# Vision transformer layer with cosine attention features and top-two expert feed-forward

A Trainium2 kernel in raw Bass, and a series of changes to it. Each change is traced through the code, then its result is given.

The kernel embeds image patches in five token tiles, normalises them, runs attention on cosine features, and routes each token to two of eight experts. The expert weights arrive as 64 pieces through seven `stage` slots: the scalar engine copies each piece's high part into `hi_w` and raises `hi_done`, and the pool or vector engine subtracts it into `lo_w` with `take_rest`, which frees the slot for SP. The expert phase is a step loop, three steps per chunk, in which PE, scalar and vector engines pass data through `act`, `hid`, `hh` and `hl` under `gu_done`, `act_ready`, `hid_ready`, `hidT_done` and `hidT_ready`. The pool scatters token rows from `xs` to `slot_x` for the overflow chunks and adds each chunk's result into `out`. Semaphore counts alone order the engines and the DMAs against one another.

## The inputs

The reference program's inputs, by name, type and shape:

~~~text
x: float32 [64, 4, 96, 96]
L0_tok_ln1_g: float32 [4096]
L0_tok_ln1_b: float32 [4096]
L0_tok_W_proj: float32 [4096, 192]
L0_tok_b_proj: float32 [192]
L0_tok_ln2_g: float32 [192]
L0_tok_ln2_b: float32 [192]
L0_attn_theta: float32 [96]
L0_attn_W_combine: float32 [192, 96]
L0_ffn_router_w: float32 [8, 192]
L0_ffn_Wg: float32 [8, 768, 192]
L0_ffn_Wu: float32 [8, 768, 192]
L0_ffn_Wd: float32 [8, 192, 768]
~~~

## The kernel

This version passes the check below. Parts that the changes do not touch are left out, as marked.

~~~python
import math
from contextlib import ExitStack
import concourse.bass as bass
from concourse import mybir
def vit_tower(nc, x, ln1_g, ln1_b, w_proj, b_proj, ln2_g, ln2_b, theta, w_comb, router,
              w_exp, out, slot_x):
    f32 = mybir.dt.float32
    f16 = mybir.dt.float16
    bf16 = mybir.dt.bfloat16
    i32 = mybir.dt.int32
    u32 = mybir.dt.uint32
    ALU = mybir.AluOpType
    ACT = mybir.ActivationFunctionType
    AX = mybir.AxisListType.X
    TILES, P, KT, TOKX = x.shape
    TOK = TOKX - 1
    ONE_Q = TOK // 32 * 32
    D = w_proj.shape[1]
    D2 = D - P
    KD = KT * P
    SEQ = 9
    IMGS = TOK // SEQ
    SPARE = 128
    NTOK = out.shape[0] - SPARE
    LAST = NTOK - (TILES - 1) * TOK
    Q = theta.shape[0]
    HEADS = 12
    DK = Q // HEADS
    HB = 4
    HA = HEADS // HB
    DX = DK + 1
    E, _, EW = w_exp.shape
    HID = 768
    W2 = 2 * HID
    BLK = 256
    STEPS = HID // BLK
    HT = BLK // P
    CHUNK = P
    MORE = (2 * NTOK - 1) // CHUNK
    CHUNKS = E + MORE
    ROW = D + (P - D2) + 2
    NP = 8
    PW = EW // NP
    STAGES = 7
    GROUPS = [(0, 3), (3, 5)]
    GN = 3
    POOL_FIRST = 52
    VEC_TILES = (1, 2, 4)
    EPS = 1e-5
    BIG = 512.0
    MAGIC = 1.5 * 2.0 ** 23
    TURN = 2 * math.pi
    ROOT_SEED = float(0x5F1FFFF9)
    ROOT = ((0.703952253, 0.703952253 * 2.38924456), (0.50000016, 1.50000048))
    EARLY = 4
    YB = 4
    PB = 4
    VEC_PIECES = tuple(range(52, 64))
    VEC_STEPS = (8, 9, 11, 12, 14, 15, 16, 17, 18, 19, 20)
    def on_pool(n):
        return n not in VEC_PIECES
    def splits_of(n, pool):
        return sum(on_pool(i) == pool for i in range(n + 1))
    def splits(n):
        return splits_of(n, on_pool(n))
    def spread(ap, dim, n):
        shape = list(ap.shape)
        shape[dim] = n
        return ap.broadcast_to(shape)
    ctx = ExitStack()
    with ctx:
        def sb(name, shape, dt=f32):
            return ctx.enter_context(nc.sbuf_tensor(name, shape, dt))
        def sem(name):
            return ctx.enter_context(nc.semaphore(name))
# ... lines 76 to 84 left out
        GS = 4
        NG = KT // GS
# ... lines 87 to 144 left out
        QP = TILES * HEADS * 32
        QT = GN * HA * TOK
        XN = 2 * GN * TOK
        LATER = 4 * ROW + 3 * CHUNK + 6 * BLK + YB * D
        SHARED = max(QP + QT + XN, LATER)
# ... lines 150 to 153 left out
        PRB = HB * HA * TOK
# ... lines 155 to 158 left out
        pick_one = yy[ONE_Q:TOKX, 0, 0, 0:TOK]
        pvT = sb("pvT", [P, 2, HA, TOK])
        rden = sb("rden", [P, HEADS])
        o = sb("o", [P, GN, Q])
        oT = sb("oT", [Q, GN, TOK])
        xs = sb("xs", [P, TILES, 2, ROW])
        top = sb("top", [P, TILES, 8])
        logit = sb("logit", [P, TILES, E])
        topi = sb("topi", [P, TILES, 8], u32)
        gexp = sb("gexp", [P, TILES])
        wsel = sb("wsel", [P, 3, TILES])
        hot = sb("hot", [P, 2, TILES, E])
        either = sb("either", [P, TILES + 1, E], bf16)
        place = sb("place", [P, TILES + 1, E])
        val = sb("val", [P, TILES, E])
        slot_val = sb("slot_val", [P, TILES, E])
        full = sb("full", [P, E])
        HALF = E // 2
        cum = sb("cum", [P, 2, HALF + E])
# ... lines 178 to 208 left out
        PARTS = 2 * D
# ... lines 210 to 213 left out
        def picks(c):
            return picks3[:, c % PB] if c % PB < 3 else picks1
        BANK = 512
        ps = ctx.enter_context(nc.psum_tensor("ps", [P, 8 * BANK], f32))
        def pcol(b, off, n, rows=P):
            return ps[0:rows, b * BANK + off:b * BANK + off + n]
        Y_BANKS = (3, 6)
        GROUP_AT = (0, 2 * BANK)
        SPARE_AT = (BANK + 256, 2 * BANK + 456)
        XN_AT = ((3 * BANK, 4 * BANK), (5 * BANK, 5 * BANK + 2 * TOK))
        TURN_BANK = (7, 0, 1, 3, 2)
        HOME = (0, 1, 7, 2, 7)
        def group_of(t):
            return 0 if t < GROUPS[0][1] else 1
        def logit_at(t):
            return (3 if t < GROUPS[0][1] else 5) * BANK + BANK - TILES * E + t * E
        def emb_at(t):
            g = group_of(t)
            return GROUP_AT[g] + (t - GROUPS[g][0]) * 256
        def ssq_at(t):
            return (7 if t < GROUPS[0][1] else 2) * BANK + 500 + t
        def in_group(g, off, n, rows):
            return ps[0:rows, GROUP_AT[g] + off:GROUP_AT[g] + off + n]
        def in_bank(g, off, width, n):
            return ps[0:TOK, GROUP_AT[g]:GROUP_AT[g] + n * 256].rearrange("p (t c) -> p t c", c=256)[:, :, off:off + width]
        def scratch(g, n, off=0):
            return ps[0:TOK, SPARE_AT[g] + off:SPARE_AT[g] + off + n]
# ... lines 241 to 282 left out
        h1_kept = sem("h1_kept")
        xn_ready = sem("xn_ready")
        xs_ready = sem("xs_ready")
        parts_high = sem("parts_high")
        parts_ready = sem("parts_ready")
        picks_ready = sem("picks_ready")
        xnT_done = sem("xnT_done")
        xnT_ready = sem("xnT_ready")
        logits_done = sem("logits_done")
        gexp_ready = sem("gexp_ready")
        hot_ready = sem("hot_ready")
        share_ready = sem("share_ready")
        either_ready = sem("either_ready")
        ranks_done = sem("ranks_done")
        place_ready = sem("place_ready")
        meta_ready = sem("meta_ready")
        meta_read = sem("meta_read")
        word_ready = sem("word_ready")
        scattered = sem("scattered")
# ... lines 302 to 317 left out
        N_CONSTS = 7 * 16
        KC = KT // 4
        NSTEP = CHUNKS * STEPS
        def vec_ssq(t):
            return t in VEC_TILES
        def tiles_before(t):
            return sum(vec_ssq(i) == vec_ssq(t) for i in range(t))
# ... lines 325 to 337 left out
        def wait_rows(eng, c):
            d = c - E
            eng.wait_ge(xc_in[d % 4], 16 * (d // 4 + 1))
        def take_rest(eng, ops, n):
            e, j = divmod(n, NP)
            to = 2 * e * EW + j * PW
            eng.wait_ge(hi_done, n + 1)
            ops.tensor_tensor(lo_w[:, to + EW:to + EW + PW], stage[:, n % STAGES, :], hi_w[:, to:to + PW],
                              ALU.subtract).then_inc(split_pool if on_pool(n) else split_vec, 1)
        block = ctx.enter_context(nc.Block())
        @block.sync
        def _(sp):
            def load_pieces(n0, n1):
                for n in range(n0, n1):
                    e, j = divmod(n, NP)
                    k = n % STAGES
                    if n >= STAGES:
                        sp.wait_ge(split_pool if on_pool(n - STAGES) else split_vec, splits(n - STAGES))
                    sp.dma_start(stage[:, k, :], w_exp[e, :, j * PW:(j + 1) * PW]).then_inc(stage_in[k], 16)
            sp.dma_start(gcol[:, :], ln1_g).then_inc(gain_in, 16)
            wsrc = w_proj.rearrange("(p k) d -> p k d", p=P)
            for j in range(4):
                ks = slice(j * KC, (j + 1) * KC)
                sp.dma_start(wraw[:, ks, :], wsrc[:, ks, :]).then_inc(w_in[j], 16)
                sp.dma_start(xbuf[:, 0, ks, :], x[0, :, ks, :]).then_inc(x0_in[j], 16)
            sp.dma_start(bcol[:, :], ln1_b).then_inc(bias_in, 16)
            sp.dma_start(xbuf[:, 1], x[1]).then_inc(x_in[1], 16)
            for dst, src in ((theta_b, theta), (ln2g_b, ln2_g), (ln2b_b, ln2_b), (bproj_b, b_proj)):
                sp.dma_start(dst[:, :], spread(src.rearrange("(o n) -> o n", o=1), 0, P)).then_inc(consts_in, 16)
            sp.dma_start(wcomb[:, :], w_comb).then_inc(consts_in, 16)
            sp.dma_start(rt1[:, :], router[0:P, :]).then_inc(consts_in, 16)
            sp.dma_start(rt2[:, :], router[P:D, :]).then_inc(consts_in, 16)
            load_pieces(0, 2 * STAGES + 2)
            sp.wait_ge(blank_ready, 1)
            sp.dma_start(slot_x[E * CHUNK:CHUNKS * CHUNK, :].rearrange("(p k) w -> p k w", k=MORE), blanks).then_inc(blank_out, 16)
            sp.dma_start(out[NTOK:NTOK + SPARE, :], blanks[0:SPARE, 0, 0:D]).then_inc(blank_out, 16)
            load_pieces(2 * STAGES + 2, 50)
            sp.wait_ge(h1_kept, len(GROUPS))
            for a, n, rows in ((0, TILES - 1, TOK), (TILES - 1, 1, LAST)):
                sp.dma_start(out[a * TOK:a * TOK + n * rows, :].rearrange("(t p) d -> p t d", p=rows),
                             h1[0:rows, a:a + n, :]).then_inc(out_base, 16)
            load_pieces(50, NP * E)
            sp.wait_ge(scattered, 16 * 2 * TILES)
            for c in range(E, CHUNKS):
                d = c - E
                if d >= 4:
                    sp.wait_ge(y_out[(c - 4) % YB], 16 * ((c - 4) // YB + 1))
                sp.dma_start(xc[:, d % 4, :], slot_x[c * CHUNK:(c + 1) * CHUNK, :]).then_inc(xc_in[d % 4], 16)
            for j in range(YB):
                sp.wait_ge(y_out[j], 16 * (CHUNKS // YB))
        @block.gpsimd
        def _(pool):
            steps = [0]
            def link(ins):
                steps[0] += 1
                ins.then_inc(pchain, 1)
                pool.wait_ge(pchain, steps[0])
# ... lines 395 to 418 left out
            def square_adds(t):
# ... lines 420 to 424 left out
                g.tensor_tensor(acc[:, 0:2], acc[:, 0:2], acc[:, 2:4], ALU.add).then_inc(ssq_ready_pool, 1)
            def rests(n0, n1):
                for n in range(n0, n1):
                    if on_pool(n):
                        take_rest(pool, g, n)
            def low_parts(gr):
                t0, t1 = GROUPS[gr]
                pool.wait_ge(parts_high, gr + 1)
                g.tensor_tensor(parts[0:TOK, t0:t1, D:P + P], xs[0:TOK, t0:t1, 0, P:D], parts[0:TOK, t0:t1, P:D], ALU.subtract)
                g.tensor_tensor(parts[0:TOK, t0:t1, P + P:], xs[0:TOK, t0:t1, 0, 0:P], parts[0:TOK, t0:t1, 0:P],
                                ALU.subtract).then_inc(parts_ready, 1)
            square_adds(0)
            g.memset(blanks[:, :, :], 0.0)
            pool.wait_ge(pool_iota, 1)
            link(g.tensor_scalar(eighth[:, :], validi[:, 0:1], MORE / CHUNK, 0.5 * MORE / CHUNK - 0.5, ALU.mult, ALU.add))
            link(g.tensor_scalar(eighth[:, :], eighth[:, :], MAGIC, None, ALU.add))
            link(g.tensor_scalar(eighth[:, :], eighth[:, :], MAGIC, -float(CHUNK), ALU.subtract, ALU.mult))
            g.tensor_scalar(blanks[:, :, ROW - 2].bitcast(i32), spare_no[:, :], eighth[:, 0:1], None, ALU.add).then_inc(blank_ready, 1)
            rests(0, 9)
            square_adds(3)
            for t in range(TILES):
                for k in range(2):
                    g.iota(xs[:, t, k, ROW - 2:ROW - 1].bitcast(i32), pattern=[[0, 1]], base=t * TOK, channel_multiplier=1)
            rests(9, 36)
            low_parts(0)
            rests(36, 39)
            low_parts(1)
            rests(39, 43)
            pool.wait_ge(place_ready, 1)
            g.tensor_tensor(meta[0:TOK, :, :, 0], spread(row_no[0:TOK, :].rearrange("p (t o) -> p t o", o=1), 2, E),
                            place[0:TOK, 0:TILES, :], ALU.subtract)
            pool.wait_ge(share_ready, 1)
            link(g.tensor_tensor(wsel[0:TOK, 1, :], wsel[0:TOK, 0, :], gexp[0:TOK, :], ALU.mult))
            for k in range(2):
                last = g.tensor_tensor(wboth[0:TOK, k], hot[0:TOK, k], spread(wsel[0:TOK, k, :].rearrange("p (t o) -> p t o", o=1), 2, E), ALU.mult)
            link(last)
            link(g.tensor_tensor(wboth[0:TOK, 2], wboth[0:TOK, 0], wboth[0:TOK, 1], ALU.add))
            link(g.tensor_copy(meta[0:TOK, :, :, 1], wboth[0:TOK, 2]))
            link(g.tensor_tensor(wboth[0:TOK, 0], wboth[0:TOK, 2], meta[0:TOK, :, :, 1], ALU.subtract))
            g.tensor_scalar(meta[0:TOK, :, :, 2], wboth[0:TOK, 0], 4096.0, None, ALU.mult).then_inc(meta_ready, 1)
            rests(43, POOL_FIRST)
            def over(w):
                return spread(w.rearrange("p (o e) -> p o e", o=1), 1, TILES)
            link(g.tensor_scalar(full[:, :], place[:, TILES, :], 1.0 / CHUNK, -1.0 / CHUNK - 0.5 + 0.5 / CHUNK, ALU.mult, ALU.add))
            link(g.tensor_scalar(full[:, :], full[:, :], MAGIC, None, ALU.add))
            more, ends = cum[:, 0, HALF:], cum[:, 1, HALF:]
            link(g.tensor_scalar(base[:, :], full[:, :], MAGIC, 0.0, ALU.subtract, ALU.max))
            link(g.tensor_copy(more, base[:, :]))
            link(g.tensor_tensor(ends, more, cum[:, 0, HALF - 1:HALF - 1 + E], ALU.add))
            link(g.tensor_tensor(more, ends, cum[:, 1, HALF - 2:HALF - 2 + E], ALU.add))
            link(g.tensor_tensor(ends, more, cum[:, 0, HALF - 4:HALF - 4 + E], ALU.add))
            g.tensor_tensor(cmp[:, :, :], c_iota[:, :, :], spread(cum[:, 1:2, HALF:], 1, MORE), ALU.subtract)
            link(g.tensor_tensor(base[:, :], ends, base[:, :], ALU.subtract))
            g.tensor_scalar(cmp[:, :, :], cmp[:, :, :], 0.0, None, ALU.is_ge)
            link(g.tensor_scalar(base[:, :], base[:, :], float(CHUNK), None, ALU.mult))
# ... lines 480 to 502 left out
            link(last)
            def scatter_rows(n0, n1):
                for n in range(n0, n1):
                    t, k = divmod(n, 2)
                    rows = TOK if t < TILES - 1 else LAST
                    pool.indirect_dma_start(
                        out=slot_x, out_offset=bass.IndirectOffsetOnAxis(ap=posi[0:rows, k, t:t + 1], axis=0),
                        in_=xs[0:rows, t, k, :], in_offset=None).then_inc(scattered, 16)
            def add_out(c):
                pool.wait_ge(y_ready, c + 1)
                if c < E:
                    rows = slot_row[:, c:c + 1]
                else:
                    wait_rows(pool, c)
                    rows = xc[:, (c - E) % 4, ROW - 2:ROW - 1].bitcast(u32)
                if c:
                    pool.wait_ge(y_out[(c - 1) % YB], 16 * ((c - 1) // YB + 1))
                pool.indirect_dma_start(
                    out=out, out_offset=bass.IndirectOffsetOnAxis(ap=rows, axis=0),
                    in_=yc[:, c % YB, :], in_offset=None, compute_op=ALU.add).then_inc(y_out[c % YB], 16)
            pool.wait_ge(blank_out, 32)
            pool.wait_ge(xs_ready, len(GROUPS))
            pool.wait_ge(out_base, 32)
            scatter_rows(0, 6)
            add_out(0)
            scatter_rows(6, 9)
            add_out(1)
            scatter_rows(9, 10)
            for c in range(2, CHUNKS):
                add_out(c)
        @block.scalar
        def _(sc):
            a = nc.scalar
            def squares(t, j0, j1):
                for j in range(j0, j1):
                    wait_x(sc, t, j * GS // KC)
                    if j == 0 and t >= 2:
                        sc.wait_ge(ssq_done, t - 1)
                    if j > 2:
# ... lines 542 to 545 left out
                    a.activation(dst, xbuf[:, t % 2, j * GS:(j + 1) * GS, 0:TOK], ACT.Square).then_inc(sq_ready, 1)
            def high_parts(n0, n1):
                for n in range(n0, n1):
                    e, j = divmod(n, NP)
                    to = 2 * e * EW + j * PW
                    if n == NP * 2:
                        sc.wait_ge(csum_ready, 1)
                    if n == NP * (EARLY - 1):
                        sc.wait_ge(blank_out, 32)
                    if n == NP * EARLY:
                        sc.wait_ge(tok_done, TILES)
                        sc.wait_ge(ssq_done, TILES)
                        sc.wait_ge(vec_consts, 1)
                    sc.wait_ge(stage_in[n % STAGES], 16 * (n // STAGES + 1))
                    a.copy(hi_w[:, to:to + PW], stage[:, n % STAGES, :]).then_inc(hi_done, 1)
# ... lines 561 to 564 left out
            def cosine(n, dst, left, turned):
                sc.wait_ge(left_ready, n + 1)
                a.activation(turned, left, ACT.Abs).then_inc(abs_ready, 1)
                sc.wait_ge(abs_ready, n + 1)
                a.activation(dst, turned, ACT.Sin, bias=halfpi[0:TOK, 0:1], scale=-TURN).then_inc(cos_ready, 1)
            def cosine_of(gr):
                t0, t1 = GROUPS[gr]
                near = in_bank(gr, 0, Q, t1 - t0)
                cosine(gr + 1, near, in_bank(gr, Q, Q, t1 - t0), near)
# ... lines 574 to 578 left out
            def load_table(kind):
                a.activation(preload[:, :], halfpi[:, :], kind)
            def attend(t):
# ... lines 582 to 584 left out
                a.activation(probs[0:TOK, t % 2].rearrange("p b a t -> p b (a t)"),
                             ps[0:TOK, 3 * BANK:7 * BANK].rearrange("p (b n) -> p b n", b=HB)[:, :, 0:HA * TOK],
                             ACT.Exp, scale=DK ** -0.5).then_inc(probs_ready, 1)
            def weighed_out(t):
                sc.wait_ge(pv_done, t + 1)
# ... lines 590 to 597 left out
            def keep_h1(g):
                t0, t1 = GROUPS[g]
                sc.wait_ge(xn_ready, g + 1)
                a.copy(h1[0:TOK, t0:t1, :], in_bank(g, 0, D, t1 - t0)).then_inc(h1_kept, 1)
            def rows(g):
                t0, t1 = GROUPS[g]
                n = t1 - t0
                sc.wait_ge(xn_ready, g + 1)
                sc.wait_ge(xnT_done, g + 1)
                if g:
                    sc.wait_ge(logits_done, g)
                for k, (at, rows_k) in enumerate(zip(XN_AT[g], (P, D2))):
                    last = a.copy(xnT[0:rows_k, k, 0:n, :], ps[0:rows_k, at:at + n * TOK].rearrange("p (t c) -> p t c", t=n))
                last.then_inc(xnT_ready, 1)
                a.copy(parts[0:TOK, t0:t1, 0:D], xs[0:TOK, t0:t1, 0, 0:D]).then_inc(parts_high, 1)
            def choice_copy(i):
                g, part_n = divmod(i, 3)
                t0, t1 = GROUPS[g]
                if part_n == 0:
                    a.copy(xs[0:TOK, t0:t1, 1, 0:D], xs[0:TOK, t0:t1, 0, 0:D])
                else:
                    ins = a.copy(xs[0:TOK, t0:t1, 2 - part_n, D:ROW - 2], xs[0:TOK, t0:t1, 0, P:D])
                    if part_n == 2:
                        ins.then_inc(xs_ready, 1)
# ... lines 622 to 624 left out
            for j in range(NG):
                squares(1, j, j + 1)
                if 3 <= j <= 5:
                    high_parts(j - 3, j - 2)
            high_parts(3, 4)
            sc.wait_ge(tok_done, 2)
            a.copy(c1_row, ps[ONE_Q:TOKX, emb_at(0):emb_at(0) + D]).then_inc(c1_ready, 1)
            load_x(3)
            high_parts(4, 5)
            for j in range(NG):
                squares(2, j, j + 1)
                if j in (3, 6):
                    high_parts(4 + j // 3, 5 + j // 3)
            theta_angle = [ps[0:TOK, 4 * BANK + i * Q:4 * BANK + (i + 1) * Q] for i in range(2)]
            cosine(0, ctheta[0:TOK, :], theta_angle[1], theta_angle[0])
            high_parts(7, 10)
            for j in range(NG):
                squares(3, j, j + 1)
                if j >= 2:
                    high_parts(8 + j, 9 + j)
                if j == 3:
                    load_x(4)
            squares(4, 0, 3)
            cosine_of(0)
            for j in range(3, NG):
                squares(4, j, j + 1)
                high_parts(13 + j, 14 + j)
            load_table(ACT.Exp)
            high_parts(21, 22)
            turned(0)
            turned(1)
            turned(2)
            high_parts(22, 24)
            attend(0)
            high_parts(24, 26)
            attend(1)
            weighed_out(0)
            high_parts(26, 27)
            attend(2)
            weighed_out(1)
            load_table(ACT.Sin)
            high_parts(27, 28)
            cosine_of(1)
            weighed_out(2)
            load_table(ACT.Exp)
            turned(3)
            turned(4)
# ... lines 672 to 674 left out
            attend(3)
            high_parts(28, 30)
            attend(4)
            weighed_out(3)
            high_parts(30, 31)
            weighed_out(4)
            high_parts(31, 34)
            outputs(3)
            outputs(4)
            high_parts(34, 38)
            rows(0)
            keep_h1(0)
            high_parts(38, 40)
            for i in range(3):
                choice_copy(i)
            rows(1)
            keep_h1(1)
            for i in range(3, 6):
                choice_copy(i)
            high_parts(40, 44)
            sc.wait_ge(hot_ready, len(GROUPS))
            for t in range(TILES):
                last = a.activation(gexp[0:TOK, t:t + 1], top[0:TOK, t, 0:1], ACT.Exp, bias=top[0:TOK, t, 1:2], scale=-1.0)
            last.then_inc(gexp_ready, 1)
            load_table(ACT.Silu)
            high_parts(44, 46)
            def silu(n):
                sc.wait_ge(gu_done, n + 1)
                if n >= 2:
                    sc.wait_ge(hid_ready, n - 1)
                a.activation(act[:, n % 2, :], pcol(n % 3, 0, BLK), ACT.Silu).then_inc(act_ready, 1)
            def hidden_high(n):
                sc.wait_ge(hidT_done, n + 1)
                a.copy(hh[:, n % 2], pcol(4 + n % 2, 0, BLK).rearrange("p (h t) -> p h t", h=HT)).then_inc(hh_ready, 1)
            def rows_high(c):
                sc.wait_ge(xcT_done, c + 1)
                a.copy(x1h[:, c % 2], pcol(7, 0, 2 * CHUNK).rearrange("p (k t) -> p k t", k=2)).then_inc(xh_ready, 1)
                if c < E:
                    a.copy(x1l[:, c % 2, :], pcol(7, 2 * CHUNK, CHUNK)).then_inc(xcT_ready, 1)
            def finish(c):
                sc.wait_ge(down_done, c + 1)
                if c < E:
                    sc.wait_ge(meta_read, c + 1)
                    w = slot_w[:, 0, c:c + 1]
                else:
                    wait_rows(sc, c)
                    w = xc[:, (c - E) % 4, ROW - 1:ROW]
                if c >= YB:
                    sc.wait_ge(y_out[c % YB], 16 * (c // YB))
                a.activation(yc[:, c % YB, :], pcol(Y_BANKS[c % 2], 0, D), ACT.Copy, scale=w).then_inc(y_ready, 1)
            rows_high(0)
            high = 46
            for n in range(NSTEP):
                c, r = divmod(n, STEPS)
                silu(n)
                if n >= 1:
                    hidden_high(n - 1)
                if r == 1 and c + 1 < CHUNKS:
                    rows_high(c + 1)
                if r == 2 and c:
                    finish(c - 1)
                if high < NP * E:
                    high_parts(high, high + 1)
                    high += 1
            hidden_high(NSTEP - 1)
            finish(CHUNKS - 1)
        @block.vector
        def _(dve):
            v = nc.vector
            steps = [0]
            def link(ins):
                steps[0] += 1
                ins.then_inc(vchain, 1)
                dve.wait_ge(vchain, steps[0])
            def rests(n0, n1):
                for n in range(n0, n1):
                    take_rest(dve, v, n)
            def mark(ins):
                steps[0] += 1
                ins.then_inc(vchain, 1)
            def root(g, step, unit=1.0):
                t0, t1 = GROUPS[g]
                n = t1 - t0
                vv, w = scratch(g, n), scratch(g, n, n)
# ... lines 759 to 774 left out
            def stats(g, src):
                t0, t1 = GROUPS[g]
                for t in range(t0, t1):
                    last = v.bn_stats(bns[0:TOK, t, :], src(t))
# ... lines 779 to 822 left out
            def halve(t):
                wait_added(dve, t, NG - 1)
                v.tensor_tensor(ssq[:, t % 2, 0:2], ssq[:, t % 2, 0:2], ssq[:, t % 2, 2:4], ALU.add).then_inc(ssq_halved, 1)
            def square_add(t, j):
                total = pcol(5, 0, GS * TOK).rearrange("p (k t) -> p k t", k=GS)
                acc = ssq[:, t % 2]
                term = sq[:, ((NG - 1) * t + j) % 2]
                dve.wait_ge(sq_ready, NG * t + j + 1)
                wait_added(dve, t, j - 1)
                ins = v.tensor_tensor(total if j < NG - 1 else acc, acc if j == 1 else total, term, ALU.add)
                ins.then_inc(sq_used_vec, 1)
# ... lines 834 to 845 left out
            link(v.tensor_scalar(whole[0:TOK, 0, :], angle[0], MAGIC, None, ALU.add))
            v.scalar_tensor_tensor(angle[1], whole[0:TOK, 0, :], -MAGIC, angle[0], ALU.add, ALU.subtract).then_inc(left_ready, 1)
            for j in range(1, NG):
                square_add(2, j)
# ... lines 850 to 852 left out
            def front(g):
                t0, t1 = GROUPS[g]
                n = t1 - t0
                dve.wait_ge(tok_done, t1)
                dve.wait_ge(ssq_done, t1)
                nm, msq = (small[0:TOK, i, t0:t1] for i in range(2))
                emb = in_bank(g, 0, D + 1, n)
                own = lambda t, w=D: emb[:, t - t0, 0:w]
                row = lambda w: spread(w[0:TOK, :].rearrange("p (o d) -> p o d", o=1), 1, n)
                rest_of = range(t0 + 1, t1)
                def less_mean(t):
                    return v.scalar_tensor_tensor(own(t), c1[0:TOK, :], small[0:TOK, 0, t:t + 1], own(t), ALU.mult, ALU.add)
                def centred(t):
                    return v.scalar_tensor_tensor(own(t), own(t), mv[0:TOK, t, 0:1], ln2g_b[0:TOK, :], ALU.subtract, ALU.mult)
                link(v.tensor_copy(nm, emb[:, :, D]))
                mark(v.tensor_tensor(msq, emb[:, :, D], nm, ALU.mult))
                less_mean(t0)
                dve.wait_ge(vchain, steps[0])
                mark(v.scalar_tensor_tensor(scratch(g, n), ps[0:TOK, ssq_at(t0):ssq_at(t0) + n], EPS, msq, ALU.add, ALU.subtract))
                less_mean(t0 + 1)
                root(g, 1)
                if n > 2:
                    less_mean(t0 + 2)
                for step in range(2, 8):
                    root(g, step)
                dve.wait_ge(vchain, steps[0])
                for t in range(t0, t1):
                    last = v.scalar_tensor_tensor(own(t), own(t), rs[0:TOK, t:t + 1], c2[0:TOK, :], ALU.mult, ALU.add)
                link(last)
                stats(g, own)
                root(g, 0)
                centred(t0)
                root(g, 1)
                centred(t0 + 1)
                root(g, 2)
                if n > 2:
                    centred(t0 + 2)
                for step in range(3, 8):
                    root(g, step)
                dve.wait_ge(vchain, steps[0])
                for t in range(t0, t1):
                    last = v.scalar_tensor_tensor(h0[0:TOK, t, :], own(t), rs[0:TOK, t:t + 1], ln2b_b[0:TOK, :], ALU.mult, ALU.add)
                link(last)
                stats(g, lambda t: h0[0:TOK, t, :])
                for step in range(8):
                    root(g, step, 1.0 / TURN)
                dve.wait_ge(vchain, steps[0])
                for t in range(t0, t1):
                    last = v.tensor_scalar(own(t, Q), h0[0:TOK, t, 0:Q], mv[0:TOK, t, 0:1], rs[0:TOK, t:t + 1], ALU.subtract, ALU.mult)
                link(last)
                turns, left, near = in_bank(g, 0, Q, n), in_bank(g, Q, Q, n), whole[0:TOK, 0:n, :]
                link(v.tensor_scalar(near, turns, MAGIC, None, ALU.add))
                v.scalar_tensor_tensor(left, near, -MAGIC, turns, ALU.add, ALU.subtract).then_inc(left_ready, 1)
            def queries(g):
                t0, t1 = GROUPS[g]
                emb = in_bank(g, 0, D + 1, t1 - t0)
                own = lambda t, w: emb[:, t - t0, 0:w]
# ... lines 910 to 923 left out
            def normed(g):
                t0, t1 = GROUPS[g]
                n = t1 - t0
                dve.wait_ge(proj_done, g + 1)
                sums = in_bank(g, 0, D, n)
                link(v.tensor_tensor(sums, h0[0:TOK, t0:t1, :], sums, ALU.add))
                stats(g, lambda t: sums[:, t - t0, :])
                for step in range(8):
                    root(g, step)
                dve.wait_ge(vchain, steps[0])
                for t in range(t0, t1):
                    last = v.tensor_scalar(xs[0:TOK, t, 0, 0:D], sums[:, t - t0, :], mv[0:TOK, t, 0:1], rs[0:TOK, t:t + 1],
                                           ALU.subtract, ALU.mult)
                last.then_inc(xn_ready, 1)
            def choose(g):
                t0, t1 = GROUPS[g]
                n = t1 - t0
                dve.wait_ge(logits_done, g + 1)
                link(v.tensor_copy(logit[0:TOK, t0:t1, :], ps[0:TOK, logit_at(t0):logit_at(t0) + n * E].rearrange("p (t e) -> p t e", e=E)))
                for t in range(t0, t1):
                    last = v.max(top[0:TOK, t, :], logit[0:TOK, t, :])
                link(last)
                for t in range(t0, t1):
                    last = v.max_index(topi[0:TOK, t, :], top[0:TOK, t, :], logit[0:TOK, t, :])
                link(last)
                choice = ps[0:TOK, 7 * BANK + 2 * t0:7 * BANK + 2 * t1].rearrange("p (t k) -> p t k", k=2)
                first = ps[0:TOK, 7 * BANK + 2 * TILES + t0 * E:7 * BANK + 2 * TILES + t1 * E].rearrange("p (t e) -> p t e", e=E)
                link(v.tensor_scalar(choice, topi[0:TOK, t0:t1, 0:2], 1.0, None, ALU.add))
                v.tensor_tensor(first, e_valid[0:TOK, t0:t1], spread(choice[:, :, 0:1], 2, E), ALU.is_equal)
                link(v.tensor_tensor(hot[0:TOK, 1, t0:t1], e_valid[0:TOK, t0:t1], spread(choice[:, :, 1:2], 2, E), ALU.is_equal))
                v.tensor_tensor(either[0:TOK, t0:t1, :], first, hot[0:TOK, 1, t0:t1], ALU.add).then_inc(either_ready, 1)
                v.tensor_copy(hot[0:TOK, 0, t0:t1], first).then_inc(hot_ready, 1)
            front(0)
            for j in range(1, 3):
                square_add(4, j)
            queries(0)
            for j in range(3, NG):
                square_add(4, j)
            halve(4)
            front(1)
            weighed(0)
            queries(1)
            weighed(1)
            weighed(2)
            normed(0)
            weighed(3)
            weighed(4)
            normed(1)
            choose(0)
            choose(1)
            def pick(c, val_c):
                if c >= PB:
                    dve.wait_ge(xcT_done, c - PB + 3)
                v.tensor_tensor(picks(c)[0:TOK], spread(slot1[0:TOK, :].rearrange("p (o c) -> p o c", o=1), 1, TILES),
                                spread(val_c, 2, CHUNK), ALU.is_equal).then_inc(picks_ready, 1)
            def shares():
                dve.wait_ge(gexp_ready, 1)
                link(v.tensor_scalar(wsel[0:TOK, 2, :], gexp[0:TOK, :], 1.0, None, ALU.add))
                v.reciprocal(wsel[0:TOK, 0, :], wsel[0:TOK, 2, :]).then_inc(share_ready, 1)
            dve.wait_ge(ranks_done, 1)
            te = TILES * E
            ranks = pcol(6, 0, te).rearrange("p (t e) -> p t e", e=E)
            chosen = ps[0:TOK, 6 * BANK + te + E:6 * BANK + 2 * te + E].rearrange("p (t e) -> p t e", e=E)
            dve.wait_ge(either_ready, len(GROUPS))
            link(v.scalar_tensor_tensor(chosen, ranks[0:TOK], 1.0, either[0:TOK, 0:TILES, :], ALU.add, ALU.mult))
            pick(0, chosen[:, :, 0:1])
            shares()
            v.tensor_copy(place[:, :, :].rearrange("p t e -> p (t e)"), pcol(6, 0, te + E)).then_inc(place_ready, 1)
            v.tensor_copy(slot_val[0:TOK], chosen)
            for c in range(1, PB):
                pick(c, chosen[:, :, c:c + 1])
            dve.wait_ge(picks_ready, PB)
            def gate(n):
                dve.wait_ge(act_ready, n + 1)
                if n >= 2:
                    dve.wait_ge(hidT_done, n - 1)
                v.tensor_tensor(hid[:, n % 2, :], act[:, n % 2, :], pcol(n % 3, BLK, BLK), ALU.mult).then_inc(hid_ready, 1)
            def hidden_low(n):
                dve.wait_ge(hh_ready, n + 1)
                v.tensor_tensor(hl[:, n % 2], pcol(4 + n % 2, 0, BLK).rearrange("p (h t) -> p h t", h=HT), hh[:, n % 2],
                                ALU.subtract).then_inc(hidT_ready, 1)
            def rows_low(c):
                dve.wait_ge(xh_ready, c + 1)
                v.tensor_tensor(x1l[:, c % 2, :], pcol(7, 0, CHUNK), x1h[:, c % 2, 0, :], ALU.subtract)
                v.tensor_tensor(x1h[D2:P, c % 2, 1, :], ps[D2:P, 7 * BANK + CHUNK:7 * BANK + 2 * CHUNK], x1h[D2:P, c % 2, 1, :],
                                ALU.subtract).then_inc(xcT_ready, 1)
            def slot_facts(c):
                dve.wait_ge(xcT_done, c + 3)
                dve.wait_ge(xcT_ready, c + 3)
                facts = pcol(7, 3 * CHUNK, 3)
                v.tensor_scalar(slot_row[:, c:c + 1], facts[:, 0:1], spare_id[:, 0:1], None, ALU.add)
                link(v.tensor_copy(slot_w[:, 1, c:c + 1], facts[:, 1:2]))
                v.scalar_tensor_tensor(slot_w[:, 0, c:c + 1], facts[:, 2:3], 1.0 / 4096, slot_w[:, 1, c:c + 1], ALU.mult, ALU.add).then_inc(meta_read, 1)
            for n in range(NSTEP):
                c, r = divmod(n, STEPS)
                gate(n)
                if n >= 1:
                    hidden_low(n - 1)
                if r == 1 and E <= c + 1 < CHUNKS:
                    rows_low(c + 1)
                if r == 1 and PB <= c + 2 < E:
                    pick(c + 2, slot_val[0:TOK, :, c + 2:c + 3])
                if r == 2 and 1 <= c <= E:
                    slot_facts(c - 1)
                if n in VEC_STEPS:
                    rests(52 + VEC_STEPS.index(n), 53 + VEC_STEPS.index(n))
                if n == VEC_STEPS[-1]:
                    rests(63, 64)
            hidden_low(NSTEP - 1)
        @block.tensor
        def _(pe):
            mm = nc.tensor.matmul
            tr = nc.tensor.transpose
            def keep_busy(bank, n):
                for _ in range(n):
                    mm(pcol(bank, 0, BANK), before[:, :], spread(ones_b[:, :].rearrange("p (o c) -> p o c", o=1), 1, BANK // P),
                       start=True, stop=True)
# ... lines 1041 to 1046 left out
            def embed(t, k0, k1):
                m = TOKX if t == 0 else TOK
                dst = ps[0:m, emb_at(t):emb_at(t) + D + 1]
                for k in range(k0, k1):
                    if k % KC == 0 and (t == 0 or k == 0):
                        wait_x(pe, t, k // KC)
                        if t == 0:
# ... lines 1054 to 1193 left out
            keep_busy_by_fours(6, 3)
            pe.wait_ge(either_ready, len(GROUPS))
            mm(pcol(6, 0, (TILES + 1) * E), before[:, :], either[:, :, :].rearrange("p t e -> p (t e)"), start=True, stop=False)
            for t in range(TILES):
# ... lines 1198 to 1204 left out
            def turn_rows(c):
# ... lines 1206 to 1212 left out
                if c < E:
                    pe.wait_ge(picks_ready, c + 1)
                    pe.wait_ge(parts_ready, len(GROUPS))
                    for part_n in range(3):
                        for t in range(TILES):
# ... lines 1218 to 1231 left out
            TOP = 8 ** MORE - 1
            def offset(c):
                return c * 2 * EW if c < E else pe.snap(offs[c % 2], min_val=0, max_val=(E - 1) * 2 * EW)
# ... lines 1235 to 1240 left out
            def gate_up(n, off):
                c, r = divmod(n, STEPS)
                if n >= 3:
                    pe.wait_ge(hid_ready, n - 2)
# ... lines 1245 to 1253 left out
                if n >= 2:
                    pe.wait_ge(hidT_ready, n - 1)
                for h in range(HT):
                    last = tr(pcol(4 + n % 2, h * P, P), hid[:, n % 2, h * P:(h + 1) * P], ident[:, :])
                last.then_inc(hidT_done, 1)
            def down(n, off):
                c, r = divmod(n, STEPS)
                y = pcol(Y_BANKS[c % 2], 0, D)
                pe.wait_ge(hidT_ready, n + 1)
                if n == STEPS:
                    pe.wait_ge(picks_ready, PB)
                if r == 0 and c >= 2:
                    pe.wait_ge(y_ready, c - 1)
                for h in range(HT):
                    k = r * HT + h
                    col = 2 * W2 + k * D
                    end = k == STEPS * HT - 1
                    mm(y, hh[:, n % 2, h, :], part_w(0, off, col, D), start=k == 0, stop=False)
                    mm(y, hh[:, n % 2, h, :], part_w(1, off, col, D), start=False, stop=False)
                    last = mm(y, hl[:, n % 2, h, :], part_w(0, off, col, D), start=False, stop=end)
                if r == STEPS - 1:
                    last.then_inc(down_done, 1)
            for n in range(NSTEP):
                c, r = divmod(n, STEPS)
                if r == 0:
                    if c < E:
                        wait_split(pe, NP * (c + 1) - 1)
                    if c == E:
                        pe.wait_ge(word_ready, 1)
# ... lines 1283 to 1288 left out
                if n >= 1:
                    turn_hidden(n - 1)
                if r == 1 and c + 1 < CHUNKS:
                    turn_rows(c + 1)
                if n >= 2:
                    down(n - 2, offset((n - 2) // STEPS))
            down(NSTEP - 2, offset(CHUNKS - 1))
            turn_hidden(NSTEP - 1)
            down(NSTEP - 1, offset(CHUNKS - 1))
def kernel(x, L0_tok_ln1_g, L0_tok_ln1_b, L0_tok_W_proj, L0_tok_b_proj, L0_tok_ln2_g, L0_tok_ln2_b,
           L0_attn_theta, L0_attn_W_combine, L0_ffn_router_w, L0_ffn_Wg, L0_ffn_Wu, L0_ffn_Wd):
# ... lines 1300 to 1302 left out
    P, PATCH, SEQ, IMGS, TILES, BLK = 128, 32, 9, 13, 5, 256
    x = np.asarray(x)
    B, C, H, W = x.shape
    tok = x.reshape(B, C, H // PATCH, PATCH, W // PATCH, PATCH).transpose(0, 2, 4, 3, 5, 1).reshape(B * SEQ, -1)
    K = tok.shape[1]
    KT = K // P
    TOK = IMGS * SEQ
# ... lines 1310 to 1314 left out
    E, HID, D = Wg.shape
# ... lines 1316 to 1329 left out
    args = [nc.dram_tensor(k, a.shape, mybir.dt.from_np(a.dtype), kind="ExternalInput").ap() for k, a in ins.items()]
    n_tok = B * SEQ
    chunks = E + (2 * n_tok - 1) // P
    args.append(nc.dram_tensor("out", (n_tok + 128, D), mybir.dt.float32, kind="ExternalOutput").ap())
    args.append(nc.dram_tensor("slot_x", (chunks * P, 2 * P + 2), mybir.dt.float32, kind="Internal").ap())
# ... lines 1335 to 1338 left out
~~~

## The check

Each version is built for the chip and then run in the instruction-level simulator with its race detector on. The run must end, and the outputs must be finite and agree with the reference within bounds. A version can fail by a data race (a PSUM bank conflict among them), a semaphore race, a deadlock, NaN or inf, wrong values, a read of memory that it has not written, or a refusal by the build. The simulator fills memory that was never written with NaN and refuses most reads of bytes that still belong to an earlier tile.

## Change 1, to the kernel above

~~~diff
--- before.py
+++ after.py
@@ -44,7 +44,7 @@
     STAGES = 7
     GROUPS = [(0, 3), (3, 5)]
     GN = 3
-    POOL_FIRST = 52
+    POOL_FIRST = 50
     VEC_TILES = (1, 2, 4)
     EPS = 1e-5
     BIG = 512.0
@@ -56,7 +56,7 @@
     YB = 4
     PB = 4
     VEC_PIECES = tuple(range(52, 64))
-    VEC_STEPS = (8, 9, 11, 12, 14, 15, 16, 17, 18, 19, 20)
+    VEC_STEPS = (3, 5, 6, 8, 9, 11, 12, 14, 15, 16, 17, 18)
     def on_pool(n):
         return n not in VEC_PIECES
     def splits_of(n, pool):
@@ -523,12 +523,11 @@
             pool.wait_ge(blank_out, 32)
             pool.wait_ge(xs_ready, len(GROUPS))
             pool.wait_ge(out_base, 32)
-            scatter_rows(0, 6)
+            rests(POOL_FIRST, 52)
+            scatter_rows(0, 5)
             add_out(0)
-            scatter_rows(6, 9)
-            add_out(1)
-            scatter_rows(9, 10)
-            for c in range(2, CHUNKS):
+            scatter_rows(5, 10)
+            for c in range(1, CHUNKS):
                 add_out(c)
         @block.scalar
         def _(sc):
@@ -684,14 +683,10 @@
             high_parts(34, 38)
             rows(0)
             keep_h1(0)
-            high_parts(38, 40)
-            for i in range(3):
-                choice_copy(i)
+            high_parts(38, 42)
             rows(1)
             keep_h1(1)
-            for i in range(3, 6):
-                choice_copy(i)
-            high_parts(40, 44)
+            high_parts(42, 45)
             sc.wait_ge(hot_ready, len(GROUPS))
             for t in range(TILES):
                 last = a.activation(gexp[0:TOK, t:t + 1], top[0:TOK, t, 0:1], ACT.Exp, bias=top[0:TOK, t, 1:2], scale=-1.0)
@@ -733,7 +728,9 @@
                     rows_high(c + 1)
                 if r == 2 and c:
                     finish(c - 1)
-                if high < NP * E:
+                if 6 <= n < 6 + 3 * len(GROUPS):
+                    choice_copy(n - 6)
+                if n >= 1 and high < NP * E:
                     high_parts(high, high + 1)
                     high += 1
             hidden_high(NSTEP - 1)
@@ -1027,8 +1024,6 @@
                     slot_facts(c - 1)
                 if n in VEC_STEPS:
                     rests(52 + VEC_STEPS.index(n), 53 + VEC_STEPS.index(n))
-                if n == VEC_STEPS[-1]:
-                    rests(63, 64)
             hidden_low(NSTEP - 1)
         @block.tensor
         def _(pe):
~~~

The change moves the `choice_copy` calls into the scalar step loop and re-spaces the `high_parts`, `rests` and scatter work across the scalar, vector and pool engines. Two things are to be checked: whether `high_parts` copies each piece exactly once, so that `hi_done` at n + 1 means piece n, and whether each `rests` in `VEC_STEPS` gets its `hi_done` count without needing later vector steps.

The scalar engine now runs `high_parts(38, 42)` and `high_parts(42, 45)`, and `high_parts(44, 46)` still follows `load_table(ACT.Silu)`. Piece 44 is therefore copied twice into the same columns of `hi_w`. The second copy waits for `stage_in[2]` at 112, which the first already had. The first copy's only signal, `hi_done` at 45, goes to the pool's `take_rest`; the `hot_ready` wait between the copies comes from `choose`, which does not wait on it. No semaphore orders the two writes, so the race detector reports a data race. A chip would suffer through the count: the second copy makes `hi_done` 46 before piece 45 is written, and `take_rest` for 45 accepts 46.

The second place breaks too. At vector step 3, `gate(3)` makes `hid_ready` 4 and `rests(52, 53)` waits for `hi_done` at 53. `silu(6)` needs `hid_ready` at 5, from `gate(4)` behind that call, so the scalar engine completes no step past 5 and `hi_done` cannot pass 47 + 5 = 52. That circle lies inside the step loop; the doubled copy runs before it.

Verdict: it fails with a data race.

Result: the version failed with a data race.

~~~text
RaceCondition: Single-core race (core 0)
WRITE(experts) without proper synchronization with prior op WRITE(experts) which is Activation instruction #126, but this WRITE is only synchronized with Activation instructions through #121.
Prior Instruction I-924 : ACT TensorCopy wait:S[stage_in2]>=112 out=[dt.float16@experts_set+44352:[[67584, 128], [1, 528]]] in=[dt.float32@stage_set+1056:[[3696, 128], [1, 528]]]  update:S[hi_done]++1
Current Instruction I-933 : ACT TensorCopy wait:S[stage_in2]>=112 out=[dt.float16@experts_set+44352:[[67584, 128], [1, 528]]] in=[dt.float32@stage_set+1056:[[3696, 128], [1, 528]]]  update:S[hi_done]++1
~~~

## Change 2, to the kernel above

~~~diff
--- before.py
+++ after.py
@@ -44,7 +44,7 @@
     STAGES = 7
     GROUPS = [(0, 3), (3, 5)]
     GN = 3
-    POOL_FIRST = 52
+    POOL_FIRST = 50
     VEC_TILES = (1, 2, 4)
     EPS = 1e-5
     BIG = 512.0
@@ -56,7 +56,7 @@
     YB = 4
     PB = 4
     VEC_PIECES = tuple(range(52, 64))
-    VEC_STEPS = (8, 9, 11, 12, 14, 15, 16, 17, 18, 19, 20)
+    VEC_STEPS = (3, 5, 6, 8, 9, 11, 12, 14, 15, 16, 17, 18)
     def on_pool(n):
         return n not in VEC_PIECES
     def splits_of(n, pool):
@@ -523,12 +523,11 @@
             pool.wait_ge(blank_out, 32)
             pool.wait_ge(xs_ready, len(GROUPS))
             pool.wait_ge(out_base, 32)
-            scatter_rows(0, 6)
+            rests(POOL_FIRST, 52)
+            scatter_rows(0, 5)
             add_out(0)
-            scatter_rows(6, 9)
-            add_out(1)
-            scatter_rows(9, 10)
-            for c in range(2, CHUNKS):
+            scatter_rows(5, 10)
+            for c in range(1, CHUNKS):
                 add_out(c)
         @block.scalar
         def _(sc):
@@ -697,7 +696,7 @@
                 last = a.activation(gexp[0:TOK, t:t + 1], top[0:TOK, t, 0:1], ACT.Exp, bias=top[0:TOK, t, 1:2], scale=-1.0)
             last.then_inc(gexp_ready, 1)
             load_table(ACT.Silu)
-            high_parts(44, 46)
+            high_parts(45, 46)
             def silu(n):
                 sc.wait_ge(gu_done, n + 1)
                 if n >= 2:
@@ -733,7 +732,9 @@
                     rows_high(c + 1)
                 if r == 2 and c:
                     finish(c - 1)
-                if high < NP * E:
+                if 6 <= n < 6 + 3 * len(GROUPS):
+                    choice_copy(n - 6)
+                if n >= 1 and high < NP * E:
                     high_parts(high, high + 1)
                     high += 1
             hidden_high(NSTEP - 1)
@@ -1027,8 +1028,6 @@
                     slot_facts(c - 1)
                 if n in VEC_STEPS:
                     rests(52 + VEC_STEPS.index(n), 53 + VEC_STEPS.index(n))
-                if n == VEC_STEPS[-1]:
-                    rests(63, 64)
             hidden_low(NSTEP - 1)
         @block.tensor
         def _(pe):
~~~

The change adds `choice_copy` calls to the scalar step loop, shifts the `high_parts` ranges, starts the vector `rests` at earlier steps and reorders the pool's tail. Two things are to be checked: whether the scalar engine can raise `hi_done` for each `VEC_STEPS` entry before it needs that vector step finished, and whether the `high_parts` calls together write every piece of `hi_w` once.

At vector step 3, `gate(3)` brings `hid_ready` to 4, then `rests(52, 53)` waits for `hi_done` at 53. `silu(6)` waits for `hid_ready` at 5, which `gate(4)` gives, behind that call. The scalar engine enters the loop with 45 copies and adds one per step from `n >= 1`, so through step 5 `hi_done` cannot pass 50. This is a circle, inside the step loop.

Before the loop stand `high_parts(40, 44)` and `high_parts(45, 46)`, and `high = 46` follows. Piece 44 is in no range, yet the copy of piece 45 makes `hi_done` 45. In `rests(43, POOL_FIRST)` the pool's `take_rest` for piece 44 waits for exactly 45 and reads `hi_w[:, to:to + PW]`. No high part was put there; the bytes are whatever the memory held before, which need not read as finite numbers.

The pool's last waits on other engines before that read, `place_ready`, `share_ready` and `hi_done`, are all raised before the step loops. The stalled loop does not hold the read back, and the subtraction meets NaN.

Verdict: it produces NaN or inf.

Result: the version produced NaN or inf.

~~~text
NonfiniteError: experts has 1079 nan elements, 1.5965317234848484%
~~~

## Change 3, to the kernel above

~~~diff
--- before.py
+++ after.py
@@ -523,12 +523,11 @@
             pool.wait_ge(blank_out, 32)
             pool.wait_ge(xs_ready, len(GROUPS))
             pool.wait_ge(out_base, 32)
-            scatter_rows(0, 6)
+            rests(POOL_FIRST, 52)
+            scatter_rows(0, 5)
             add_out(0)
-            scatter_rows(6, 9)
-            add_out(1)
-            scatter_rows(9, 10)
-            for c in range(2, CHUNKS):
+            scatter_rows(5, 10)
+            for c in range(1, CHUNKS):
                 add_out(c)
         @block.scalar
         def _(sc):
~~~

The change issues five scatters before `add_out(0)` and five after it, ahead of all other `add_out` calls, and adds a `rests(POOL_FIRST, 52)` call. Two things are to be checked: whether `scattered` reaches its full count without waiting on a chunk that itself needs it, and whether the pool's `rests` ranges still cover each of its pieces exactly once.

`scatter_rows(0, 5)` and `scatter_rows(5, 10)` issue ten DMAs of 16 each, giving the 160 that SP awaits as `16 * 2 * TILES`. Between the halves stands `add_out(0)`, which waits for `y_ready` at 1. Chunk 0 is below `E`, so it skips `wait_rows`. `finish(0)` needs `down_done` and `meta_read`, takes its weight from `slot_w`, and skips `y_out` because 0 is below `YB`. In the printed lines only SP waits on `scattered`, ahead of its loop over `range(E, CHUNKS)`, and scalar step 5 runs `finish(0)` before the copy of piece 51, which the pool's `take_rest` awaits before any scatter, so the second half does not wait on itself. Every `add_out` from `E` up follows the tenth scatter, and `add_out(1)` still waits for `y_out[0]` at 16, which keeps the accumulations in order.

The pool's ranges 0–9, 9–36, 36–39, 39–43 and `rests(43, POOL_FIRST)` hold pieces 0 to 51 once each. `POOL_FIRST` is 52, so the added call runs over an empty range. SP's largest demand on `split_pool` is 52, for piece 58, and that count is raised before any scatter. The vector engine keeps pieces 52 to 63: eleven `VEC_STEPS` and `rests(63, 64)`.

Verdict: it passes the check.

Result: the version passed the check.

## Change 4, on top of change 3

~~~diff
--- before.py
+++ after.py
@@ -44,7 +44,7 @@
     STAGES = 7
     GROUPS = [(0, 3), (3, 5)]
     GN = 3
-    POOL_FIRST = 52
+    POOL_FIRST = 50
     VEC_TILES = (1, 2, 4)
     EPS = 1e-5
     BIG = 512.0
@@ -56,7 +56,7 @@
     YB = 4
     PB = 4
     VEC_PIECES = tuple(range(52, 64))
-    VEC_STEPS = (8, 9, 11, 12, 14, 15, 16, 17, 18, 19, 20)
+    VEC_STEPS = (3, 5, 6, 8, 9, 11, 12, 14, 15, 16, 17, 18)
     def on_pool(n):
         return n not in VEC_PIECES
     def splits_of(n, pool):
@@ -165,6 +165,7 @@
         top = sb("top", [P, TILES, 8])
         logit = sb("logit", [P, TILES, E])
         topi = sb("topi", [P, TILES, 8], u32)
+        gap = sb("gap", [P, TILES])
         gexp = sb("gexp", [P, TILES])
         wsel = sb("wsel", [P, 3, TILES])
         hot = sb("hot", [P, 2, TILES, E])
@@ -289,6 +290,7 @@
         xnT_done = sem("xnT_done")
         xnT_ready = sem("xnT_ready")
         logits_done = sem("logits_done")
+        gap_ready = sem("gap_ready")
         gexp_ready = sem("gexp_ready")
         hot_ready = sem("hot_ready")
         share_ready = sem("share_ready")
@@ -445,11 +447,11 @@
             for t in range(TILES):
                 for k in range(2):
                     g.iota(xs[:, t, k, ROW - 2:ROW - 1].bitcast(i32), pattern=[[0, 1]], base=t * TOK, channel_multiplier=1)
-            rests(9, 36)
+            rests(9, 43)
             low_parts(0)
-            rests(36, 39)
+            rests(43, 45)
             low_parts(1)
-            rests(39, 43)
+            rests(45, POOL_FIRST)
             pool.wait_ge(place_ready, 1)
             g.tensor_tensor(meta[0:TOK, :, :, 0], spread(row_no[0:TOK, :].rearrange("p (t o) -> p t o", o=1), 2, E),
                             place[0:TOK, 0:TILES, :], ALU.subtract)
@@ -462,7 +464,6 @@
             link(g.tensor_copy(meta[0:TOK, :, :, 1], wboth[0:TOK, 2]))
             link(g.tensor_tensor(wboth[0:TOK, 0], wboth[0:TOK, 2], meta[0:TOK, :, :, 1], ALU.subtract))
             g.tensor_scalar(meta[0:TOK, :, :, 2], wboth[0:TOK, 0], 4096.0, None, ALU.mult).then_inc(meta_ready, 1)
-            rests(43, POOL_FIRST)
             def over(w):
                 return spread(w.rearrange("p (o e) -> p o e", o=1), 1, TILES)
             link(g.tensor_scalar(full[:, :], place[:, TILES, :], 1.0 / CHUNK, -1.0 / CHUNK - 0.5 + 0.5 / CHUNK, ALU.mult, ALU.add))
@@ -683,20 +684,14 @@
             high_parts(34, 38)
             rows(0)
             keep_h1(0)
-            high_parts(38, 40)
-            for i in range(3):
-                choice_copy(i)
+            high_parts(38, 42)
             rows(1)
             keep_h1(1)
-            for i in range(3, 6):
-                choice_copy(i)
-            high_parts(40, 44)
-            sc.wait_ge(hot_ready, len(GROUPS))
-            for t in range(TILES):
-                last = a.activation(gexp[0:TOK, t:t + 1], top[0:TOK, t, 0:1], ACT.Exp, bias=top[0:TOK, t, 1:2], scale=-1.0)
-            last.then_inc(gexp_ready, 1)
+            high_parts(42, 48)
+            sc.wait_ge(gap_ready, 1)
+            a.activation(gexp[0:TOK, :], gap[0:TOK, :], ACT.Exp).then_inc(gexp_ready, 1)
             load_table(ACT.Silu)
-            high_parts(44, 46)
+            high_parts(48, 50)
             def silu(n):
                 sc.wait_ge(gu_done, n + 1)
                 if n >= 2:
@@ -722,7 +717,7 @@
                     sc.wait_ge(y_out[c % YB], 16 * (c // YB))
                 a.activation(yc[:, c % YB, :], pcol(Y_BANKS[c % 2], 0, D), ACT.Copy, scale=w).then_inc(y_ready, 1)
             rows_high(0)
-            high = 46
+            high = 50
             for n in range(NSTEP):
                 c, r = divmod(n, STEPS)
                 silu(n)
@@ -732,7 +727,9 @@
                     rows_high(c + 1)
                 if r == 2 and c:
                     finish(c - 1)
-                if high < NP * E:
+                if n < 3 * len(GROUPS):
+                    choice_copy(n)
+                if n >= 2 and high < NP * E:
                     high_parts(high, high + 1)
                     high += 1
             hidden_high(NSTEP - 1)
@@ -952,6 +949,9 @@
                 link(v.tensor_tensor(hot[0:TOK, 1, t0:t1], e_valid[0:TOK, t0:t1], spread(choice[:, :, 1:2], 2, E), ALU.is_equal))
                 v.tensor_tensor(either[0:TOK, t0:t1, :], first, hot[0:TOK, 1, t0:t1], ALU.add).then_inc(either_ready, 1)
                 v.tensor_copy(hot[0:TOK, 0, t0:t1], first).then_inc(hot_ready, 1)
+            def gap_of_top():
+                dve.wait_ge(hot_ready, len(GROUPS))
+                v.tensor_tensor(gap[0:TOK, :], top[0:TOK, :, 1], top[0:TOK, :, 0], ALU.subtract).then_inc(gap_ready, 1)
             front(0)
             for j in range(1, 3):
                 square_add(4, j)
@@ -970,6 +970,7 @@
             normed(1)
             choose(0)
             choose(1)
+            gap_of_top()
             def pick(c, val_c):
                 if c >= PB:
                     dve.wait_ge(xcT_done, c - PB + 3)
@@ -989,9 +990,8 @@
             shares()
             v.tensor_copy(place[:, :, :].rearrange("p t e -> p (t e)"), pcol(6, 0, te + E)).then_inc(place_ready, 1)
             v.tensor_copy(slot_val[0:TOK], chosen)
-            for c in range(1, PB):
-                pick(c, chosen[:, :, c:c + 1])
-            dve.wait_ge(picks_ready, PB)
+            pick(1, chosen[:, :, 1:2])
+            dve.wait_ge(picks_ready, 2)
             def gate(n):
                 dve.wait_ge(act_ready, n + 1)
                 if n >= 2:
@@ -1020,14 +1020,12 @@
                     hidden_low(n - 1)
                 if r == 1 and E <= c + 1 < CHUNKS:
                     rows_low(c + 1)
-                if r == 1 and PB <= c + 2 < E:
+                if r == 1 and c + 2 < E:
                     pick(c + 2, slot_val[0:TOK, :, c + 2:c + 3])
                 if r == 2 and 1 <= c <= E:
                     slot_facts(c - 1)
                 if n in VEC_STEPS:
                     rests(52 + VEC_STEPS.index(n), 53 + VEC_STEPS.index(n))
-                if n == VEC_STEPS[-1]:
-                    rests(63, 64)
             hidden_low(NSTEP - 1)
         @block.tensor
         def _(pe):
@@ -1259,8 +1257,6 @@
                 c, r = divmod(n, STEPS)
                 y = pcol(Y_BANKS[c % 2], 0, D)
                 pe.wait_ge(hidT_ready, n + 1)
-                if n == STEPS:
-                    pe.wait_ge(picks_ready, PB)
                 if r == 0 and c >= 2:
                     pe.wait_ge(y_ready, c - 1)
                 for h in range(HT):
~~~

The change computes the gate exponent from a new `gap` buffer, defers `choice_copy` and two picks into the step loops, and redistributes `high_parts` and `rests`. Two things are to be checked: whether all reads of `chosen` finish before `down` writes bank 6 without the `picks_ready` wait, and whether each `rests` in `VEC_STEPS` gets its `hi_done` count without needing later vector steps.

`pick(0)`, the copy into `slot_val` and `pick(1, chosen[:, :, 1:2])` read `chosen` in bank 6; later picks read `slot_val`. The vector engine then waits for `picks_ready` at 2. The Trainium skill's page "PSUM — Partial Sum Buffer" makes its queue strict FIFO and an attached increment a completion signal, so the earlier reads are over. `Y_BANKS[1]` is 6, first written in the step loop by `down(3)`, which waits for `hidT_ready` at 4. `hidden_low(3)` raises that after the vector engine's wait, so the write follows the reads.

From `n >= 2` scalar step s copies piece 48 + s. Vector step 3 needs piece 52, from scalar step 4, whose `hidden_high(3)` uses the product of `gate(3)`, issued before that `rests`. Pieces 53 and 54 pair steps 5 and 6; `finish(0)` at step 5 needs `slot_facts(0)`, also before the `rests`. Pieces 55 to 63 come at scalar steps 7 to 15 for vector steps 8 to 18. Slots follow: piece 57, copied at step 9, needs pool piece 50, which the pool takes once `choice_copy(5)` at step 5 brings `xs_ready` to 2; pieces 59 to 63, copied at steps 11 to 15, need vector pieces 52 to 56, taken at vector steps 3 to 9.

Verdict: it passes the check.

Result: the version passed the check.

## Change 5, to the kernel above

~~~diff
--- before.py
+++ after.py
@@ -733,7 +733,9 @@
                     rows_high(c + 1)
                 if r == 2 and c:
                     finish(c - 1)
-                if high < NP * E:
+                if 6 <= n < 6 + 3 * len(GROUPS):
+                    choice_copy(n - 6)
+                if n >= 1 and high < NP * E:
                     high_parts(high, high + 1)
                     high += 1
             hidden_high(NSTEP - 1)
@@ -1027,8 +1029,6 @@
                     slot_facts(c - 1)
                 if n in VEC_STEPS:
                     rests(52 + VEC_STEPS.index(n), 53 + VEC_STEPS.index(n))
-                if n == VEC_STEPS[-1]:
-                    rests(63, 64)
             hidden_low(NSTEP - 1)
         @block.tensor
         def _(pe):
~~~

The change adds `choice_copy` calls at scalar steps 6 to 11, starts the loop's `high_parts` one step later, and removes the vector engine's `rests(63, 64)`. Two things are to be checked: whether `xs` is no longer written once `xs_ready` lets `scatter_rows` read it, and whether the remaining `rests` calls cover every piece that `split_vec` must count.

The `choice_copy(i)` loops after `keep_h1(0)` and `keep_h1(1)` still stand, and `choice_copy(2)` and `choice_copy(5)` there bring `xs_ready` to 2, all that the pool asks. The step loop then writes `xs` again. The newest scalar work that the pool awaits before scattering is piece 51, `hi_done` at 52. The loop copies piece 45 + n from step 1, so that is step 6. At step 8 `choice_copy(2)` writes columns `D:ROW - 2` of `xs[0:TOK, t0:t1, 0]` for tiles 0 to 2, and the first scatter reads `xs[0:rows, t, k, :]` with t and k 0. Nothing orders the two: a data race. The rewrite stores equal values, so this overlap alone would not harm a chip.

Eleven `VEC_STEPS` cover pieces 52 to 62, and the pool stops at 51. Piece 63 is never taken, and `split_vec` ends at 11 where `splits(63)` is 12. That concerns chunk 7, from step 21. `finish(4)` at scalar step 17 already needs `y_out[0]`, hence `add_out(0)` and the scatters before it, so the race comes first.

Verdict: it fails with a data race.

Result: the version failed with a data race.

~~~text
RaceCondition: Single-core race (core 0)
READ(xs) without proper synchronization with prior op WRITE(xs) which is Activation instruction #176, but this READ is only synchronized with Activation instructions through #166. The current op is SDMA packets on SWDGE queue 0 (qPoolDynamic) engines 0,1,2,3,4,5,6,7,8,9,10,11,12 (#0 on engine 0).
Prior Instruction I-1015 : ACT TensorCopy out=[dt.float32@xs_set+192:[[2580, 117], [516, 3], [1, 64]]] in=[dt.float32@xs_set+128:[[2580, 117], [516, 3], [1, 64]]]  update:S[xs_ready]++1
[cut]
~~~
